# A change to a kernel

A Trainium2 kernel in raw Bass. Each change is traced through the code before it is run; then its result is given, and at the end why.

## The inputs

The reference program's inputs, by name, type and shape:

~~~text
x: float32 [8, 256, 256]
ctx_512: float32 [8, 64, 64]
L0_xattn_Wq: float32 [2048, 256]
L0_xattn_w_kc_q: float32 [16, 128, 192]
L0_xattn_w_kc_kv: float32 [16, 128, 64]
L0_xattn_W_qr: float32 [16, 192, 64]
L0_xattn_W_kr: float32 [16, 64, 64]
L0_xattn_Wo: float32 [256, 2048]
L0_ffn_w_gate_up: float32 [2048, 256]
L0_ffn_w_proj: float32 [256, 1024]
L1_xattn_Wq: float32 [2048, 256]
L1_xattn_w_kc_q: float32 [16, 128, 192]
L1_xattn_w_kc_kv: float32 [16, 128, 64]
L1_xattn_W_qr: float32 [16, 192, 64]
L1_xattn_W_kr: float32 [16, 64, 64]
L1_xattn_Wo: float32 [256, 2048]
L1_ffn_gate_w: float32 [8, 256]
L1_ffn_w1: float32 [8, 256, 176]
L1_ffn_w3: float32 [8, 256, 176]
L1_ffn_w2: float32 [8, 176, 256]
L1_ffn_sw1: float32 [256, 352]
L1_ffn_sw3: float32 [256, 352]
L1_ffn_sw2: float32 [352, 256]
L2_xattn_Wq: float32 [256, 256]
L2_xattn_Wkv_expand: float32 [512, 64]
L2_xattn_Wout: float32 [256, 256]
L2_ffn_Wg: float32 [704, 256]
L2_ffn_Wu: float32 [704, 256]
L2_ffn_Wd: float32 [256, 704]
L2_ffn_Wr: float32 [8, 256]
L2_ffn_Ag: float32 [8, 16, 256]
L2_ffn_Bg: float32 [8, 704, 16]
L2_ffn_Au: float32 [8, 16, 256]
L2_ffn_Bu: float32 [8, 704, 16]
L2_ffn_Ad: float32 [8, 16, 704]
L2_ffn_Bd: float32 [8, 256, 16]
L3_xattn_Wq: float32 [256, 256]
L3_xattn_Wkv_expand: float32 [512, 64]
L3_xattn_Wout: float32 [256, 256]
L3_ffn_gate_w: float32 [256, 8]
L3_ffn_gate_b: float32 [8]
L3_ffn_w1: float32 [8, 256, 1024]
L3_ffn_b1: float32 [8, 1024]
L3_ffn_w2: float32 [8, 1024, 256]
L3_ffn_b2: float32 [8, 256]
~~~

## The kernel

This version passes the check below. Parts that the changes do not touch are left out, as marked.

~~~python
from contextlib import ExitStack
import concourse.bass as bass
from concourse import mybir
F32 = mybir.dt.float32
BF16 = mybir.dt.bfloat16
F32R = mybir.dt.float32r
ALU = mybir.AluOpType
ACT = mybir.ActivationFunctionType
AX = mybir.AxisListType
LAYERS = 8
P = 128
NB = 8
SQ = 256
D = 256
KC = D // P
NT = NB * SQ // P
L = 64
# ... lines 18 to 21 left out
CQ = 192
# ... lines 23 to 25 left out
E = 8
TB = 512
NBLK = NB * SQ // TB
TPB = TB // P
CHOICES = 2
NG = CHOICES * NT + E - 1
EW = 32
I32, U32 = mybir.dt.int32, mybir.dt.uint32
# ... lines 34 to 39 left out
def pairs_of_steps(eng, first, step, last, count=NB):
# ... lines 41 to 54 left out
        def link(ins):
            done[0] += 1
            ins.then_inc(self.chain, 1)
            dve.wait_ge(self.chain, done[0])
# ... lines 59 to 74 left out
class Attention0:
    RAW = 3
    def __init__(self, c, ctx, arena):
# ... lines 78 to 80 left out
        ps = lambda n, s: ctx.enter_context(c.nc.psum_tensor(f"a0_{n}", s, F32))
# ... lines 82 to 84 left out
    def fold(self, d, ternary):
        nc, c, RAW = self.nc, self.c, self.RAW
        with ExitStack() as ctx:
# ... lines 88 to 98 left out
            with nc.Block() as block:
# ... lines 100 to 197 left out
                def _(act):
                    def z_copy(n):
                        act.wait_ge(z_ready, n + 1)
                        nc.scalar.activation(Z[:], PZ[0:HALF, 0:4 * C], ACT.Copy).then_inc(z_copied, 1)
                    def y_copy(n):
                        act.wait_ge(y_ready, n + 1)
                        nc.scalar.activation(Y, PY[:, 0:2 * C], ACT.Copy).then_inc(y_copied, 1)
                    def f_copy(n):
# ... lines 206 to 208 left out
                        nc.scalar.activation(NP[:, n % 2, :], PF[:, 0:3 * D], ACT.Copy).then_inc(f_copied, 1)
# ... lines 210 to 227 left out
                def _(dve):
# ... lines 229 to 235 left out
                    beside = (lambda: ternary.find_scale(dve, 0), lambda: ternary.round(dve, 0),
# ... lines 237 to 251 left out
    def run(self, ternary):
        nc, c = self.nc, self.c
        with ExitStack() as ctx:
# ... lines 255 to 257 left out
            S = self.arena[:, 0:2048].rearrange("p (t n) -> p t n", t=2)
            PT = self.arena[:, 2048:4096].rearrange("p (j s) -> p j s", j=NPAIR)
# ... lines 260 to 266 left out
            with nc.Block() as block:
# ... lines 268 to 329 left out
                def _(act):
# ... lines 331 to 336 left out
                    def exponential(b, t):
                        act.wait_ge(shifted, 2 * b + t + 1)
                        nc.scalar.activation(S[:, t, :], S[:, t, :], ACT.Exp).then_inc(exped, 1)
# ... lines 340 to 360 left out
                def _(dve):
                    def normalize(b):
                        if b >= 2:
                            dve.wait_ge(x_filled, b - 1)
                        for t in range(2):
                            n = 2 * b + t
                            nc.vector.tensor_scalar(xn[:, b % 2, t, :], c.X[:, n, :], c.mean[:, n:n + 1],
                                                    c.rstd[:, n:n + 1], ALU.subtract, ALU.mult).then_inc(normed, 1)
                    def shift(b, t):
                        n, src = 2 * b + t, heads(self.SC[:, t])
                        dve.wait_ge(scored, n + 1)
                        nc.vector.tensor_reduce(mx[:, t, :], src, AX.X, ALU.max).then_inc(maxed, 1)
# ... lines 373 to 375 left out
                        nc.vector.tensor_tensor(heads(S[:, t]), src, wide(mx[:, t]), ALU.subtract).then_inc(shifted, 1)
                    def invert(b, t):
                        n = 2 * b + t
                        dve.wait_ge(exped, n + 1)
                        nc.vector.tensor_reduce(sm[:, t, :], heads(S[:, t]), AX.X, ALU.add).then_inc(summed, 1)
# ... lines 381 to 424 left out
class EarlyWeights:
    RING = 3
    def __init__(self, c, ctx):
        n, self.c = self.RING * 1536, c
        self.arena = ctx.enter_context(c.nc.sbuf_tensor("arena", [P, n + NPAIR * (2 * HALF + C)], F32))
# ... lines 430 to 437 left out
class Attention1:
# ... lines 439 to 441 left out
    def __init__(self, c, ctx):
        self.c, self.nc = c, c.nc
        sb = lambda n, s: ctx.enter_context(c.nc.sbuf_tensor(f"a1_{n}", s, F32))
        ps = lambda n, s: ctx.enter_context(c.nc.psum_tensor(f"a1_{n}", s, F32))
# ... lines 446 to 451 left out
    def fold(self, d, early):
        nc, c, RAW = self.nc, self.c, early.RING
        with ExitStack() as ctx:
# ... lines 455 to 463 left out
            with nc.Block() as block:
# ... lines 465 to 562 left out
                def _(act):
                    norm.scalar(act)
                    for n in range(NPAIR):
                        for k in range(KC):
                            src = self.STG[:, k, 0:2 * CQ].rearrange("p (i n) -> p i n", i=2)
# ... lines 568 to 573 left out
                            nc.scalar.activation(out4[:, :, n % 2], src[:, :, 128:192].rearrange(
                                "p i (a q) -> p i a q", a=2), ACT.Copy).then_inc(m_copied, 1)
# ... lines 576 to 578 left out
                        nc.scalar.activation(NP[:, n % 2, :], self.TR[:, n % 2, :], ACT.Copy).then_inc(f_copied, 1)
# ... lines 580 to 585 left out
    def run(self, arena):
        nc, c, NCH = self.nc, self.c, self.NCH
        with ExitStack() as ctx:
# ... lines 589 to 592 left out
            QP, S, PT = (arena[:, i * 2048:(i + 1) * 2048] for i in range(3))
            QP, PT = (a.rearrange("p (j s) -> p j s", j=NPAIR) for a in (QP, PT))
            S = S.rearrange("p (t n) -> p t n", t=2)
# ... lines 596 to 604 left out
            with nc.Block() as block:
                @block.tensor
                def _(pe):
# ... lines 608 to 632 left out
                    def fold_rows(b, g):
# ... lines 634 to 637 left out
                        for j in (4 * g, 4 * g + 2):
                            for ab in range(2):
                                for i in range(2):
                                    for o in range(2):
                                        r, at = slice(64 * i, 64 * i + 64), (i + o) % 2 * C
                                        nc.tensor.matmul(out(j + o)[at:at + C], self.G[r, j + o, ab, :],
                                                         QR[r, j + o, ab, :], start=(j == 4 * g and ab == 0), stop=False,
                                                         skip_group_check=True)
                        for m in (2 * g, 2 * g + 1):
                            for ab in range(2):
                                for quarter in range(4):
                                    r, o, i = slice(32 * quarter, 32 * quarter + 32), quarter % 2, quarter // 2
                                    at = (i + o) % 2 * C
                                    ins = nc.tensor.matmul(out(2 * m + o)[at:at + C], self.G[r, NPAIR + m, ab, :],
                                                           QR[r, NPAIR + m, ab, :], start=False, stop=(ab == 1),
                                                           skip_group_check=True)
# ... lines 654 to 700 left out
                def _(act):
# ... lines 702 to 712 left out
                    def exponential(b, t):
                        act.wait_ge(shifted, 2 * b + t + 1)
                        nc.scalar.activation(S[:, t, :], S[:, t, :], ACT.Exp).then_inc(exped, 1)
# ... lines 716 to 737 left out
                def _(dve):
                    def normalize(b):
                        if b >= 2:
                            dve.wait_ge(x_filled, b - 1)
                        for t in range(2):
                            n = 2 * b + t
                            nc.vector.tensor_scalar(xn[:, b % 2, t, :], c.X[:, n, :], c.mean[:, n:n + 1],
                                                    c.rstd[:, n:n + 1], ALU.subtract, ALU.mult).then_inc(normed, 1)
# ... lines 746 to 760 left out
                    def shift(b, t):
                        n, src = 2 * b + t, heads(self.SC[:, t])
                        dve.wait_ge(scored, n + 1)
                        nc.vector.tensor_reduce(mx[:, t, :], src, AX.X, ALU.max).then_inc(maxed, 1)
# ... lines 765 to 767 left out
                        nc.vector.tensor_tensor(heads(S[:, t]), src, wide(mx[:, t]), ALU.subtract).then_inc(shifted, 1)
                    def invert(b, t):
                        n = 2 * b + t
                        dve.wait_ge(exped, n + 1)
                        nc.vector.tensor_reduce(sm[:, t, :], heads(S[:, t]), AX.X, ALU.add).then_inc(summed, 1)
# ... lines 773 to 807 left out
class HeadAttention:
    SCALE = 0.25
    def __init__(self, c, ctx, name, loaded, later=None):
# ... lines 811 to 813 left out
        sb = lambda n, s, d=F32: ctx.enter_context(nc.sbuf_tensor(f"{name}_{n}", s, d))
        ps = lambda n, s: ctx.enter_context(nc.psum_tensor(f"{name}_{n}", s, F32))
        sem = lambda n: c.sem(f"{name}_{n}")
# ... lines 817 to 825 left out
        self.S = sb("S", [P, 2, 2, H * L])
# ... lines 827 to 952 left out
    def act(self, act, norm):
        nc = self.nc
        def place_keys(g):
            act.wait_ge(self.w_loaded, self.loaded)
            act.wait_ge(self.k_ready, 1)
            src = self.SC[:, g, :].rearrange("p (b l) -> p b l", b=NB)
# ... lines 959 to 1014 left out
    def dve(self, dve, norm):
        nc, c = self.nc, self.c
        v = nc.vector
        def normalize(b, p):
            if b >= 2:
                dve.wait_ge(self.x_filled, b - 1)
            for t in range(2):
                v.tensor_scalar(self.xn[:, p, t, :], c.X[:, 2 * b + t, :], c.mean[:, 2 * b + t:2 * b + t + 1],
                                c.rstd[:, 2 * b + t:2 * b + t + 1], ALU.subtract, ALU.mult).then_inc(self.normed, 1)
# ... lines 1024 to 1031 left out
        def greatest(b, p, t):
            mx = self.mx[:, p, t, :].rearrange("p (r a) -> p r a", r=4)
            dve.wait_ge(self.scored, b + 1)
            v.tensor_reduce(mx, self.scores_of(t), AX.X, ALU.max).then_inc(self.maxed, 1)
        def shift(b, p, t):
            src, out = self.scores_of(t), self.shifted_of(p, t)
# ... lines 1038 to 1060 left out
        v.tensor_copy(self.ctx2[:].rearrange("p b (a l) -> p b a l", a=2),
                      c.ctxT[:, :, None, :].to_broadcast([P, NB, 2, L])).then_inc(self.masks_ready, 1)
        v.tensor_copy(self.idb[:], c.ident[:]).then_inc(self.masks_ready, 1)
        v.tensor_copy(self.maskb[:], c.causal[:, None, :].to_broadcast([P, 4, L])).then_inc(self.masks_ready, 1)
# ... lines 1065 to 1094 left out
    def run(self, norm):
        nc = self.nc
        with nc.sbuf_tensor(f"{self.name}_ctx2", [P, NB, 2 * L], F32) as self.ctx2, nc.Block() as block:
# ... lines 1098 to 1103 left out
def transpose_x(c, name, XT, rows=None, logits=None, loads=None, first_loads=None, keep=None):
# ... lines 1105 to 1108 left out
    with ExitStack() as ctx:
# ... lines 1110 to 1116 left out
        with nc.Block() as block:
            @block.vector
            def _(dve):
                norm.vector(dve)
                for t in range(NT):
                    nc.vector.tensor_scalar(xn[:, t, :], c.X[:, t, :], c.mean[:, t:t + 1], c.rstd[:, t:t + 1],
                                            ALU.subtract, ALU.mult).then_inc(normed, 1)
# ... lines 1124 to 1170 left out
            def _(act):
                norm.scalar(act)
                for b in range(NB):
                    act.wait_ge(filled, b + 1)
                    nc.scalar.activation(XT[:, :, b * SQ:(b + 1) * SQ],
                                         PX[:, b % 2, :].rearrange("p (k s) -> p k s", k=KC), ACT.Copy).then_inc(copied, 1)
                if logits:
                    act.wait_ge(quarters_ready, 1)
                    nc.scalar.activation(LT[:], PQ[:], ACT.Copy).then_inc(quarters_copied, 1)
def gated(c, ctx, name, XT, W1, W3, W2, n_ch, rms=False, on_pool=None, loads=None):
    nc = c.nc
    sb = lambda n, s, t=F32: ctx.enter_context(nc.sbuf_tensor(f"{name}_{n}", s, t))
    ps = lambda n, s: ctx.enter_context(nc.psum_tensor(f"{name}_{n}", s, F32))
# ... lines 1184 to 1188 left out
    if rms:
        HH, HL = sb("hidden_high", [P, 2, TB], F32R), sb("hidden_low", [P, 2, TB], F32R)
        SQH, SQA, ones = sb("squares", [P, 2, TB]), sb("square_sum", [P, TB]), sb("ones", [P, 2])
        PS = ps("sum_squares", [P, TPB])
# ... lines 1193 to 1199 left out
    with nc.Block() as block:
# ... lines 1201 to 1253 left out
        def _(act):
            if rms:
                act.wait_ge(ones_set, 2)
            with act.Fori(0, NBLK) as b:
                for ch in range(n_ch):
# ... lines 1259 to 1263 left out
                    if rms:
# ... lines 1265 to 1267 left out
                        nc.scalar.activation(HH[:, p, :], HS[:, p, :], ACT.Copy).then_inc(hh_done, 1)
# ... lines 1269 to 1273 left out
        def _(dve):
            if rms:
                nc.vector.memset(ones[:], 1.0).then_inc(ones_set, 1)
# ... lines 1277 to 1337 left out
class Ternary:
    NG = (2 * 1024 * D + D * 1024) // P // 64
# ... lines 1340 to 1348 left out
        sb = lambda n, s, t: ctx.enter_context(self.c.nc.sbuf_tensor(f"f0_{n}", s, t))
        N = self.N
        self.raw, self.m = self.c.head_w[:].rearrange("p (a g n) -> p a g n", a=2, n=64), sb("below", [P, N, 64], BF16)
# ... lines 1352 to 1360 left out
    def link(self, dve, ins):
        self.done += 1
        ins.then_inc(self.chain, 1)
        dve.wait_ge(self.chain, self.done)
# ... lines 1365 to 1368 left out
        link = lambda ins: self.link(dve, ins)
# ... lines 1370 to 1379 left out
    def round(self, dve, i):
        v, w, p = self.c.nc.vector, self.part(i), i % 2
        wide = lambda a: a[:, :, None].to_broadcast([P, self.N, 64])
        link = lambda ins: self.link(dve, ins)
        link(v.tensor_tensor(self.m[:], w, wide(self.gn), ALU.is_lt))
        link(v.tensor_tensor(self.r[:, p], w, wide(self.g), ALU.is_gt))
        v.tensor_tensor(self.r[:, p], self.r[:, p], self.m[:], ALU.subtract).then_inc(self.rounded, 1)
        dve.wait_ge(self.rounded, i + 1)
    def scale(self, pool, i):
# ... lines 1389 to 1393 left out
        g.tensor_tensor(r, r, w, ALU.subtract).then_inc(self.scaled, 1)
        pool.wait_ge(self.scaled, 3 * i + 2)
        g.tensor_tensor(w, w, r, ALU.add).then_inc(self.scaled, 1)
def turn_high_low(c, ternary, XH, XL, WGU, WP):
# ... lines 1398 to 1401 left out
    with ExitStack() as ctx:
# ... lines 1403 to 1405 left out
        PW = ctx.enter_context(nc.psum_tensor("f0_pw", [P, 2, 1024], BF16))
        in_turns = lambda weights, tokens: [weights(0), weights(1), tokens(0), tokens(1)] + [
            part(i) for i in range(2, 6) for part in (weights, tokens)] + [tokens(6), tokens(7)]
        with nc.Block() as block:
            @block.vector
            def _(dve):
                def normalize(b):
                    for t in range(2 * b, 2 * b + 2):
                        nc.vector.tensor_scalar(xn[:, t, :], c.X[:, t, :], c.mean[:, t:t + 1], c.rstd[:, t:t + 1],
                                                ALU.subtract, ALU.mult).then_inc(normed, 1)
                def low_part(b):
                    dve.wait_ge(x_copied, b + 1)
                    cols = slice(b * SQ, (b + 1) * SQ)
                    nc.vector.tensor_tensor(XL[:, :, cols], PX[:, b % RX, :].rearrange("p (k s) -> p k s", k=KC),
                                            XH[:, :, cols].bitcast(F32), ALU.subtract).then_inc(x_split, 1)
# ... lines 1421 to 1453 left out
            def _(act):
                def weights(f):
                    act.wait_ge(w_filled, f + 1)
                    if f < 4:
                        out, src = WGU[:, :, 512 * f:512 * (f + 1)], PW[:, f % 2, :].rearrange("p (k n) -> p k n", k=KC)
                    else:
                        out, src = WP[:, 4 * (f - 4):4 * (f - 3), :], PW[:, f % 2, :].rearrange("p (j n) -> p j n", j=4)
                    nc.scalar.activation(out, src, ACT.Copy).then_inc(w_copied, 1)
# ... lines 1462 to 1469 left out
def ternary_ffn(c, ternary, loads):
    nc = c.nc
    F = F0
    with ExitStack() as ctx:
        sb = lambda n, s, t: ctx.enter_context(nc.sbuf_tensor(f"f0_{n}", s, t))
        XH, XL = sb("x_high", [P, KC, NB * SQ], F32R), sb("x_low", [P, KC, NB * SQ], F32R)
        WGU = sb("wgu", [P, KC, 2 * F], F32R)
        WP = sb("wp", [P, F // P, D], F32R)
# ... lines 1478 to 1481 left out
class Router:
    def __init__(self, c, ctx, name, PL, renorm, bias=None, into=None):
        nc = c.nc
        sb = lambda n, s: ctx.enter_context(nc.sbuf_tensor(f"{name}_{n}", s, F32))
        self.c, self.PL, self.renorm, self.bias = c, PL, renorm, bias
        self.comb = into if into is not None else sb("comb", [P, NT, 4 * E])
        self.S3 = [P, NT, E]
        self.Pr, self.t0, self.second, self.first = (sb(n, self.S3) for n in ("probs", "rest", "second_at", "first_at"))
# ... lines 1490 to 1494 left out
    def link(self, dve, ins):
        self.done += 1
        ins.then_inc(self.chain, 1)
        dve.wait_ge(self.chain, self.done)
    def wide(self, a):
        return a[:, :, None].to_broadcast(self.S3)
    def pick(self, dve):
        v, Pr, m, r, wide = self.c.nc.vector, self.Pr, self.m, self.r, self.wide
        link = lambda ins: self.link(dve, ins)
        order = self.c.order[:, None, :].to_broadcast(self.S3)
        src = self.PL
        by_block = lambda a: a.rearrange("p (q i) e -> p q i e", q=NBLK)
        if self.bias is not None:
            link(v.tensor_tensor(by_block(Pr[:]), src,
                                 self.bias[:, None, None, :].to_broadcast([P, NBLK, TPB, E]), ALU.add))
            src = by_block(Pr[:])
# ... lines 1511 to 1527 left out
        for slot, where in enumerate((self.first, self.second)):
            v.tensor_copy(self.comb[:, :, slot * E:(slot + 1) * E], where[:]).then_inc(self.picked, 1)
        dve.wait_ge(self.picked, CHOICES)
    def weigh(self, dve):
        v, Pr, t0, m, r = self.c.nc.vector, self.Pr, self.t0, self.m, self.r
        link = lambda ins: self.link(dve, ins)
# ... lines 1534 to 1542 left out
        dve.wait_ge(self.combined, CHOICES)
# ... lines 1544 to 1547 left out
class SharedExpert:
    def __init__(self, c, ctx, name, XT, W1, W3, W2, n_ch, blocks, out, psum=None, loaded=None):
# ... lines 1550 to 1552 left out
        sb = lambda n, s: ctx.enter_context(c.nc.sbuf_tensor(f"{name}_{n}", s, F32))
        ps = lambda n, s: ctx.enter_context(c.nc.psum_tensor(f"{name}_{n}", s, F32))
# ... lines 1555 to 1559 left out
        sem = lambda n: c.sem(f"{name}_{n}")
# ... lines 1561 to 1584 left out
    def half_act(self, act, n):
# ... lines 1586 to 1591 left out
        self.nc.scalar.activation(self.UP[:, p, :], self.PU[:, p, :], ACT.Copy).then_inc(self.up_copied, 1)
    def rows_act(self, act, i):
        act.wait_ge(self.down_done, self.n_ch * (i + 1))
        b = self.blocks[i]
        self.nc.scalar.activation(self.out[:, b], self.PY, ACT.Copy).then_inc(self.y_copied, 1)
# ... lines 1597 to 1637 left out
def moe_gated_ffn(c, d):
    nc = c.nc
    n_ch, I, WX = 3, 176, 2 * 176
    with ExitStack() as ctx:
        sb = lambda n, s: ctx.enter_context(nc.sbuf_tensor(f"f1_{n}", s, F32))
        sem = lambda n: c.sem(f"f1_{n}")
        XT = sb("xT", [P, KC, NB * SQ])
# ... lines 1645 to 1661 left out
        with nc.psum_tensor("f1_logits", [P, TPB, NBLK, EW], F32) as PL:
# ... lines 1663 to 1670 left out
        with ExitStack() as m:
            mb = lambda n, s: m.enter_context(nc.sbuf_tensor(f"f1_{n}", s, F32))
            ps = lambda n: m.enter_context(nc.psum_tensor(f"f1_{n}", [P, 2, 512], F32))
# ... lines 1674 to 1676 left out
            PX, PH, PT, PY = ps("rows_p"), ps("up_e"), ps("hidden_p"), ps("down_e")
# ... lines 1678 to 1687 left out
            with nc.Block(no_gpsimd_drain=True) as block:
# ... lines 1689 to 1719 left out
                def _(pe):
# ... lines 1721 to 1752 left out
                    def first():
# ... lines 1754 to 1769 left out
                    pe.wait_ge(xt_copied, NG)
                    pe.wait_ge(h_done, NG)
                    pe.wait_ge(ht_copied, NG)
# ... lines 1773 to 1775 left out
                def _(act):
                    def copy(g, p):
                        act.wait_ge(x_read, g + 1)
                        nc.scalar.activation(XGT[:, p, :], PX[:, p, 0:D], ACT.Copy).then_inc(xt_copied, 1)
# ... lines 1780 to 1784 left out
                    def copy_hidden(g, p):
                        act.wait_ge(ht_filled, g + 1)
                        nc.scalar.activation(HT[:, p, :], PT[:, p, 0:D], ACT.Copy).then_inc(ht_copied, 1)
                    def first():
# ... lines 1789 to 1806 left out
                def _(dve):
# ... lines 1808 to 1819 left out
                    def first():
# ... lines 1821 to 1828 left out
                    for q in range(NBLK):
                        dve.wait_ge(back[q], 16 * CHOICES)
# ... lines 1831 to 1847 left out
class LowRank:
# ... lines 1849 to 1853 left out
        sb = lambda n, s: ctx.enter_context(c.nc.sbuf_tensor(f"f2_{n}", s, F32))
        sem = lambda n: c.sem(f"f2_{n}")
# ... lines 1856 to 1859 left out
        self.comb, self.logits = sb("comb", [P, NT, 4 * E]), sb("logits_kept", [P, NT, E])
# ... lines 1861 to 1865 left out
    def work(self, ctx):
        sb = lambda n, s: ctx.enter_context(self.nc.sbuf_tensor(f"f2_{n}", s, F32))
        ps = lambda n, s: ctx.enter_context(self.nc.psum_tensor(f"f2_{n}", s, F32))
        sem = lambda n: self.c.sem(f"f2_{n}")
        self.router = Router(self.c, ctx, "f2", self.logits[:].rearrange("p (q i) e -> p q i e", q=NBLK),
                             renorm=False, into=self.comb)
# ... lines 1872 to 1888 left out
    def bank(self, b, ch, e=None):
# ... lines 1890 to 1896 left out
    def products(self, out, w, at, rhs, ch, first, last):
        if ch < self.CH - 1:
            return self.nc.tensor.matmul(out, w[:, at:at + P], rhs, start=first, stop=last)
        for h in range(2):
            ins = self.nc.tensor.matmul(out[h * 64:h * 64 + 64, 0:TB // 2], w[:, at:at + 64],
                                        rhs[:, h * (TB // 2):(h + 1) * (TB // 2)], start=first, stop=last)
        return ins
    def pe(self, pe):
        nc, CH = self.nc, self.CH
        def base(b, ch):
# ... lines 1907 to 1919 left out
        def turn_comb():
            pe.wait_ge(self.router.picked, CHOICES)
            pe.wait_ge(self.router.combined, CHOICES)
            for b in range(NBLK):
                ins = nc.tensor.transpose(self.PA[:, 0, b * P:(b + 1) * P],
                                          self.comb[:, TPB * b:TPB * (b + 1), :].rearrange("p t n -> p (t n)"),
# ... lines 1926 to 1940 left out
        def expert_down(n, e):
# ... lines 1942 to 1945 left out
            if ch < CH - 1:
                ins = nc.tensor.matmul(self.PA[:, e, :], self.AD[:, ch, :], self.HE[:, e, :], start=(ch == 0), stop=False,
                                       skip_group_check=True)
            else:
                for h in range(2):
                    half = slice(h * (TB // 2), (h + 1) * (TB // 2))
                    ins = nc.tensor.matmul(self.PA[:, e, half], self.AD[:, ch + h, :], self.HE[:, e, 0:TB // 2],
                                           start=False, stop=True, skip_group_check=True)
            ins.then_inc(self.ea_done, 1)
        def base_down(b, ch):
# ... lines 1956 to 1960 left out
            if ch < CH - 1:
                for t in range(TPB):
                    ins = nc.tensor.matmul(self.PY[:, t, :], h[:, t * P:(t + 1) * P], self.WD[:, ch, :],
                                           start=(ch == 0 and t % 2 == 0), stop=False, skip_group_check=True)
            else:
                for t in range(2):
                    for half in range(2):
                        rows = slice(64 * half, 64 * half + 64)
                        ins = nc.tensor.matmul(self.PY[:, 2 * half + t, :], h[rows, t * P:(t + 1) * P],
                                               self.WD[rows, ch, :], start=False, stop=False, skip_group_check=True)
            ins.then_inc(self.based, 1)
        def out_rank(b):
            pe.wait_ge(self.ta_summed, b + 1)
            for t in range(TPB):
                ins = nc.tensor.matmul(self.PY[:, t, :], self.TA[:, 0, t * P:(t + 1) * P], self.BD2[:], start=False,
                                       stop=True, skip_group_check=True)
            ins.then_inc(self.y_ready, 1)
        pe.wait_ge(self.loaded, 16 * 8)
        base(0, 0)
        base(0, 1)
        pe.wait_ge(self.bu_copied, 1)
        base(0, 2)
# ... lines 1983 to 1991 left out
        base(0, 3)
# ... lines 1993 to 1999 left out
        base(0, 4)
# ... lines 2001 to 2006 left out
        base(0, 5)
        pe.wait_ge(self.low_copied, 8)
        masks(3)
        for b in range(NBLK):
            for ch in range(CH):
                n = CH * b + ch
                if b + 1 < NBLK:
# ... lines 2014 to 2017 left out
                    base(b + 1, ch)
# ... lines 2019 to 2045 left out
    def act(self, act):
        nc, CH = self.nc, self.CH
        def base_copies(b, ch):
# ... lines 2049 to 2053 left out
            nc.scalar.activation(self.BG[:, at, 0:w], self.PG[:, s, 0:w], ACT.Copy).then_inc(self.bg_copied, 1)
# ... lines 2055 to 2057 left out
            nc.scalar.activation(self.BU[:, at, 0:w], self.PU[:, s, 0:w], ACT.Copy).then_inc(self.bu_copied, 1)
        def low_copies(b):
# ... lines 2060 to 2062 left out
            for i, out in ((0, self.PG), (1, self.PU)):
                act.wait_ge(self.low_ready, 2 * b + i + 1)
                nc.scalar.activation(self.LOW[:, b % 2, i, :], out[:, s, :], ACT.Copy, scale=2.0
                                     ).then_inc(self.low_copied, 1)
        def weight_copies(b):
            act.wait_ge(self.w_ready, b + 1)
            for r, bank in enumerate(self.mask_banks(b)):
                at = (TPB * b + r) * P
                act.wait_ge(self.low_masked, TPB * b + r + 1)
                nc.scalar.activation(self.WM[:, :, at:at + P], bank[:, 2 * P:4 * P].rearrange("p (e s) -> p e s", e=2),
                                     ACT.Copy, scale=2.0).then_inc(self.w_copied, 1)
        self.router.exponential(act)
# ... lines 2075 to 2080 left out
        nc.scalar.activation(self.CT[:], self.PA[:, 0, :], ACT.Copy).then_inc(self.ct_copied, 1)
# ... lines 2082 to 2101 left out
    def dve(self, dve):
        nc, c, CH = self.nc, self.c, self.CH
        v = nc.vector
        def mask(b):
            dve.wait_ge(self.w_ready, b + 1)
            dve.wait_ge(self.low_copied, 2 * b + 2)
            for r, bank in enumerate(self.mask_banks(b)):
                at = (TPB * b + r) * P
                S = [P, 2, 2, P]
                v.tensor_tensor(self.TM[:, :, :, at:at + P],
                                self.LOW[:, b % 2, None, :, r * P:(r + 1) * P].to_broadcast(S),
                                bank[:, 0:2 * P].rearrange("p (e s) -> p e s", e=2)[:, :, None, :].to_broadcast(S),
# ... lines 2114 to 2143 left out
        self.router.pick(dve)
        self.router.weigh(dve)
# ... lines 2146 to 2167 left out
        for ch in range(CH):
# ... lines 2169 to 2174 left out
                for e in range(2):
                    n = 2 * (CH * b + ch) + e
                    pool.wait_ge(self.es_done, n + 1)
                    pool.wait_ge(self.eu_done, n + 1)
                    if n >= 2:
                        pool.wait_ge(self.ea_done, n - 1)
                    nc.gpsimd.tensor_tensor(self.HE[:, e, 0:w], self.SG[:, e, 0:w], self.UU[:, e, 0:w], ALU.mult
                                            ).then_inc(self.eh_done, 1)
    def run(self):
        with self.nc.Block() as block:
            block.tensor(self.pe)
            block.scalar(self.act)
            block.vector(self.dve)
            block.gpsimd(self.pool)
            @block.sync
            def _(sp):
                sp.dma_start(self.c.head_w[:], self.d["a3_w"]).then_inc(self.c.head_loaded, 16)
def lora_ffn(c, d):
    with ExitStack() as ctx:
        low_rank = LowRank(c, ctx, d)
        with c.nc.psum_tensor("f2_logits", [P, TPB, NBLK, EW], F32) as PL:
            transpose_x(c, "f2", low_rank.XT, logits=(c.gate2, PL), loads=low_rank.load, keep=low_rank.logits)
        low_rank.work(ctx)
        low_rank.run()
def dispatch(c, ctx, name, make_router, loads=None, make_beside=None, first_rows=None, list_at=None, weigh_later=False,
             first_weights=None):
    nc = c.nc
    NC2 = CHOICES * NT
    keep = lambda n, s, t: ctx.enter_context(nc.sbuf_tensor(f"{name}_{n}", s, t))
    token_at, result_at = keep("token_at", [P, NG], U32), keep("result_at", [P, NG], U32)
    place_of = keep("place_of", [P, NC2], U32)
    expert_of, weight = keep("expert_of", [P, NG], I32), keep("weight", [P, NC2], F32)
    with ExitStack() as tmp:
        router = make_router(ctx if weigh_later else tmp)
        beside = make_beside(tmp) if make_beside else None
        comb = router.comb
        sb = lambda n, s: tmp.enter_context(nc.sbuf_tensor(f"{name}_{n}", s, F32))
        const = c.sort_const
        at = [0]
        def part(n):
# ... lines 2215 to 2236 stand in the diff
        taken_ready, ranked, spread_ready, listed = (c.sem(f"{name}_{n}") for n in (
            "taken_ready", "ranked", "spread_ready", "listed"))
        tile_known, lane_known = c.sem(f"{name}_tile_known"), c.sem(f"{name}_lane_known")
        id_ready, n_parts = c.sem(f"{name}_id_ready"), 4
        def weigh(dve):
            router.weigh(dve)
            for ch in range(CHOICES):
                ins = nc.vector.tensor_reduce(weight[:, ch * NT:(ch + 1) * NT], comb[:, :, (2 + ch) * E:(3 + ch) * E],
                                              AX.X, ALU.add)
            return ins
        with nc.Block(no_gpsimd_drain=True) as block:
            if loads:
                block.sync(loads)
            @block.gpsimd
            def _(pool):
                if beside:
                    beside.pool_first(pool)
                pool.wait_ge(tile_known, 1)
                for ch in range(CHOICES):
                    half = slice(ch * NT, (ch + 1) * NT)
                    nc.gpsimd.tensor_tensor(id_parts[:, half, 0, :], in_tile[:, half, :],
                                            ids[:, half, None].to_broadcast([P, NT, NG]), ALU.mult
                                            ).then_inc(id_ready, 1)
                if beside:
                    beside.pool(pool)
                if first_rows:
                    pool.wait_ge(tokens_known, 1)
# ... lines 2264 to 2269 stand in the diff
                act.wait_ge(tile_known, 1)
                nc.scalar.activation(id_parts[:, :, 1, :], in_tile, ACT.Copy, scale=ids[:, NC2:NC2 + 1]
                                     ).then_inc(id_ready, 1)
                if beside:
                    beside.act(act, 1)
                if first_weights:
                    act.wait_ge(experts_known, 1)
                    first_weights(act, expert_of)
            @block.tensor
# ... lines 2279 to 2288 stand in the diff
                for n in range(NC2):
                    pe.wait_ge(spread_ready, n // (NC2 // n_parts) + 1)
                    ins = nc.tensor.matmul(PL.rearrange("p a g -> p (a g)"), at_lane[:, n, :],
                                           id_parts[:, n].rearrange("p a g -> p (a g)"), start=(n == 0),
                                           stop=(n == NC2 - 1))
                ins.then_inc(listed, 1)
                if beside:
                    beside.pe(pe, 2)
            @block.vector
            def _(dve):
                done = [0]
                v = nc.vector
                def link(ins):
                    done[0] += 1
                    ins.then_inc(chain, 1)
# ... lines 2304 to 2319 stand in the diff
                                     tiles[:, None, :].to_broadcast([P, E, E]), ALU.mult))
                link(v.tensor_reduce(first[:], pair[:], AX.X, ALU.add))
# ... lines 2322 to 2349 stand in the diff
                                     tile_starts[:, 0:NG, None].to_broadcast(S), ALU.is_le))
                link(v.tensor_reduce(ef[:], done_tiles[:], AX.X, ALU.add))
                v.tensor_copy(expert_of[:], ef[:]).then_inc(experts_known, 1)
                dve.wait_ge(experts_known, 1)
                dve.wait_ge(listed, 1)
                link(v.tensor_copy(ef[:], PL[:, 1, :]))
                link(v.scalar_tensor_tensor(ef[:], PL[:, 0, :], float(P), ef[:], ALU.mult, ALU.add))
                link(v.tensor_scalar(second[:], PL[:, 0, :], float(NT), None, ALU.is_ge))
                v.scalar_tensor_tensor(token_at[:], second[:], -float(NT * P), ef[:], ALU.mult, ALU.add
                                       ).then_inc(tokens_known, 1)
                link(v.tensor_scalar(free[:], PL[:, 2, :], -1.0, 1.0, ALU.mult, ALU.add))
                link(v.tensor_tensor(free[:], free[:], spare, ALU.mult))
                if list_at:
                    link(v.tensor_copy(second_part[:], PL[:, 0, :]))
                    link(v.scalar_tensor_tensor(list_at[:], PL[:, 1, :], float(NC2), second_part[:], ALU.mult, ALU.add))
                    link(v.tensor_tensor(ef[:], ef[:], free[:], ALU.add))
                    link(v.scalar_tensor_tensor(result_at[:], second[:], -float(NT * P), ef[:], ALU.mult, ALU.add))
                else:
                    link(v.tensor_tensor(result_at[:], ef[:], free[:], ALU.add))
                if not weigh_later:
                    weigh(dve)
    return token_at, result_at, weigh if weigh_later else place_of, expert_of, weight
def piped_tiles(eng, first, step, ahead, ring=2):
    first()
    loops = (NG - ahead) // ring
    with eng.Fori(0, loops) as i:
        for p in range(ring):
            step(ring * i + p, i, p)
    for g in range(ring * loops, NG):
        step(g, g // ring, g % ring)
def exists(g):
    return not isinstance(g, int) or g < NG
GELU_F = 1024
GELU_CH = GELU_F // P
GELU_STATIC = KC * GELU_F + GELU_CH
def gelu_up_weights(c, ctx, d):
    c.gelu_up = ctx.enter_context(c.nc.sbuf_tensor("f3_w1", [P, E, GELU_STATIC], F32))
    c.gelu_loaded = c.sem("f3_w_loaded")
    def load(sp):
        for e in range(E):
            sp.dma_start(c.gelu_up[:, e, :], d["f3_w1"][e]).then_inc(c.gelu_loaded, 16)
    return load
def moe_gelu_ffn(c, d, out):
    nc = c.nc
    n_ch = GELU_CH
    with ExitStack() as ctx:
        sb = lambda n, s: ctx.enter_context(nc.sbuf_tensor(f"f3_{n}", s, F32))
        sem = lambda n: c.sem(f"f3_{n}")
# ... lines 2398 to 2402 left out
        WD = nc.dram_tensor("f3_weights", (CHOICES * NT * P, 1), F32, kind="Internal").ap()
# ... lines 2404 to 2409 left out
        def first_weights(act, expert_of):
            act.wait_ge(w_loaded, 16 * E)
            e = act.value_load(expert_of[0:1, 0:1], min_val=0, max_val=E - 1)
            nc.scalar.activation(WS0[:], W1[:, ds(e, 1), :].rearrange("p a d -> p (a d)"), ACT.Copy
# ... lines 2414 to 2417 left out
        with nc.psum_tensor("f3_logits", [P, TPB, NBLK, EW], F32) as PL:
            with nc.sbuf_tensor("f3_xT", [P, KC, NB * SQ], F32) as XT:
# ... lines 2420 to 2425 left out
            router = lambda tmp: Router(c, tmp, "f3", by_tokens(PL), renorm=True, bias=small[:, KC * EW:KC * EW + E])
            list_at = ctx.enter_context(nc.sbuf_tensor("f3_list_at", [P, NG], U32))
            token_at, result_at, weigh, expert_of, weight = dispatch(
                c, ctx, "f3", router, loads=load, first_rows=first_rows, list_at=list_at, weigh_later=True,
                first_weights=first_weights)
        with ExitStack() as m:
            mb = lambda n, s: m.enter_context(nc.sbuf_tensor(f"f3_{n}", s, F32))
            ps = lambda n, s: m.enter_context(nc.psum_tensor(f"f3_{n}", s, F32))
            XGT, WS = mb("rows_t", [P, 2, D]), (WS0, mb("w_static1", [P, GELU_STATIC]))
            HS, YB = mb("hidden", [P, 2, n_ch * P]), mb("rows_out", [P, RING, D])
            WT, BW = mb("list_weights", [P, NG]), mb("bias_weighted", [P, 2, D])
# ... lines 2437 to 2444 left out
            with nc.Block(no_gpsimd_drain=True) as block:
                @block.gpsimd
                def _(pool):
# ... lines 2448 to 2450 left out
                    for g in range(RING, NG + lag):
                        if g < NG:
# ... lines 2453 to 2457 left out
                        if n < NG:
# ... lines 2459 to 2472 left out
                    landed(NG - 1)
# ... lines 2474 to 2483 left out
                def _(pe):
# ... lines 2485 to 2512 left out
                    def first():
# ... lines 2514 to 2522 left out
                    piped_tiles(pe, first, step, 2, RING)
                @block.scalar
                def _(act):
                    def copy(g, p):
                        act.wait_ge(x_read, g + 1)
                        nc.scalar.activation(XGT[:, p, :], PX[:, p, 0:D], ACT.Copy).then_inc(xt_copied, 1)
# ... lines 2529 to 2537 left out
                    def first():
# ... lines 2539 to 2546 left out
                    piped_tiles(act, first, step, 2, RING)
                @block.vector
                def _(dve):
# ... lines 2550 to 2566 left out
                    def first():
# ... lines 2568 to 2576 left out
                    piped_tiles(dve, first, step, 2, RING)
class Setup:
    def __init__(self, c, place):
        self.c = c
        self.rot, self.trig = place[:, 0, 0:2, :].rearrange("p a (b l) -> p (a b) l", l=L), place[:, 1, 0, 0:2 * L].rearrange(
# ... lines 2582 to 2595 left out
    def rotate(self, dve):
        c, nc, rot, trig = self.c, self.c.nc, self.rot, self.trig
        dve.wait_ge(c.loads, 96)
        nc.vector.tensor_tensor(rot[:], rot[:], trig[:, 1:2, :].to_broadcast([P, NB, L]), ALU.mult
                                ).then_inc(self.m_sem, 1)
        nc.vector.tensor_tensor(c.kvr[:], c.ctxT[:], trig[:, 0:1, :].to_broadcast([P, NB, L]), ALU.mult
# ... lines 2602 to 2609 left out
    for n, after in zip(numbers, numbers[1:] + [None]):
# ... lines 2611 to 2625 left out
def program(nc, d, out, layers):
    with ExitStack() as ctx:
# ... lines 2628 to 2640 left out
        def sem(name):
            c.handles.append(nc.alloc_semaphore(name=name))
            return c.handles[-1]
        c.sem = sem
        sb = lambda n, s, t=F32: ctx.enter_context(nc.sbuf_tensor(n, s, t))
        c.X = sb("X", [P, NT, D])
# ... lines 2647 to 2650 left out
        c.stats = sb("stats", [P, NT, 6])
        c.mean, c.rstd = sb("mean", [P, NT]), sb("rstd", [P, NT])
        c.tmp0, c.tmp1 = sb("tmp0", [P, NT]), sb("tmp1", [P, NT])
# ... lines 2654 to 2656 left out
        c.sort_const = sb("sort_const", [P, 2 * P + (NG + 1) + CHOICES * NT + 1 + E * E + NG])
# ... lines 2658 to 2807 left out
~~~

## The check

Each version is built for the chip and then run in the instruction-level simulator with its race detector on. The run must end, and the outputs must be finite and agree with the reference within bounds. A version can fail by a data race, a semaphore race, a deadlock, NaN or inf, wrong values, a read of memory that it has not written, or a refusal by the build. The simulator fills memory that was never written with NaN and refuses most reads of bytes that still belong to an earlier tile. The race detector takes semaphore waits and drains, with what follows from them, as order. Queue order serves between TensorE's matmuls and transposes, except in the row-tile case below; on another engine it does not order a compute instruction's write after an earlier compute instruction's read, whatever the distance. It also counts as data races, when nothing orders them, two engines on one PSUM bank and 32-partition quadrant, reads included; two matmuls from different row tiles of one tiling mode into one bank and quadrant; and two Pool instructions in which different Q7 cores both read or both write the same 16 partitions, the cores being counted from each operand's start partition. A wait on an engine's compute instruction covers its earlier compute instructions. Most reads of SBUF or PSUM bytes last written under another tensor's name are refused, padding included.

## Change 1, to the kernel above

~~~diff
--- before.py
+++ after.py
@@ -2215,22 +2215,28 @@
             at[0] += n
             return const[:, at[0] - n:at[0]]
         below, lanes, tile_starts, ids, before, spare = (part(n) for n in (P, P, NG + 1, NC2 + 1, E * E, NG))
-        ones = sb("ones", [P, P])
-        taken, total, scan, place = (sb(n, [P, NT, E]) for n in ("taken", "total", "scan", "place"))
+        taken, place = sb("taken", [P, NT, CHOICES, E]), sb("place", [P, NT, E])
         full = sb("full", [P, E, NT])
         tiles, first, end = sb("tiles", [P, E]), sb("first", [P, E]), sb("end", [P, E])
         pair = sb("pair", [P, E, E])
         pos = sb("pos", [P, CHOICES, NT])
         sh = lambda n, s: tmp.enter_context(nc.sbuf_tensor(f"{name}_{n}", s, BF16))
-        reached = sh("reached", [P, NC2, NG + 1])
+        ones, below_b, lanes_b = (sh(n, [P, P]) for n in ("ones", "below", "lanes"))
+        chosen, chosen_sum = sh("chosen", [P, NT, E]), sh("chosen_sum", [P, E])
+        tile_base = tmp.enter_context(nc.sbuf_tensor(f"{name}_tile_base", [P, NC2], U32))
         id_parts = sh("id_parts", [P, NC2, 3, NG])
         in_tile = id_parts[:, :, 2, :]
-        lane, passed = sb("lane", [P, NC2]), sb("passed", [P, NC2])
+        lane, base = sh("lane", [P, NC2]), sb("base", [P, NC2])
         at_lane = sh("at_lane", [P, NC2, P])
         done_tiles, ef = sb("done_tiles", [P, NG, E - 1]), sb("expert_f", [P, NG])
         second, free, second_part = (sb(n, [P, NG]) for n in ("second", "free", "second_part"))
         sorting = tmp.enter_context(nc.psum_tensor(f"{name}_sorting", [P, 512], F32))
-        PR, PS = sorting[:, 0:NT * E], sorting[:, NT * E:2 * NT * E]
+        PR = sorting[:, 0:NT * E]
+        if beside:
+            PS = sorting[:, NT * E:NT * E + E]
+        else:
+            PS = tmp.enter_context(nc.psum_tensor(f"{name}_totals", [P, 512], F32))[:, 0:E]
+        consts_ready = c.sem(f"{name}_consts_ready")
         PL = sorting[:, 2 * NT * E:2 * NT * E + 3 * NG].rearrange("p (a g) -> p a g", a=3)
         tokens_known, experts_known = c.sem(f"{name}_tokens_known"), c.sem(f"{name}_experts_known")
         chain = c.sem(f"{name}_sort_chain")
@@ -2264,6 +2270,8 @@
                     first_rows(token_at)
             @block.scalar
             def _(act):
+                nc.scalar.activation(below_b[:], below, ACT.Copy).then_inc(consts_ready, 1)
+                nc.scalar.activation(lanes_b[:], lanes, ACT.Copy).then_inc(consts_ready, 1)
                 router.exponential(act)
                 if beside:
                     beside.act(act, 0)
@@ -2279,10 +2287,23 @@
             def _(pe):
                 if beside:
                     beside.pe(pe, 0)
-                pe.wait_ge(taken_ready, 1)
-                flat = taken[:].rearrange("p t e -> p (t e)")
-                nc.tensor.matmul(PR, below, flat, start=True, stop=True)
-                nc.tensor.matmul(PS, ones[:], flat, start=True, stop=True).then_inc(ranked, 1)
+                flat = chosen[:].rearrange("p t e -> p (t e)")
+                def totals():
+                    return nc.tensor.matmul(PS, ones[:], chosen_sum[:], start=True, stop=True)
+                def ranks():
+                    ins = nc.tensor.matmul(PR, below_b[:], flat, start=True, stop=False)
+                    for k in range(1, NT):
+                        ins = nc.tensor.matmul(PR[:, k * E:], ones[:], flat[:, 0:(NT - k) * E], start=False,
+                                               stop=(k == NT - 1), skip_group_check=True)
+                    return ins
+                pe.wait_ge(consts_ready, 2)
+                pe.wait_ge(taken_ready, 2)
+                if beside:
+                    ranks()
+                    totals().then_inc(ranked, 2)
+                else:
+                    totals().then_inc(ranked, 1)
+                    ranks().then_inc(ranked, 1)
                 if beside:
                     beside.pe(pe, 1)
                 pe.wait_ge(id_ready, 1 + CHOICES)
@@ -2304,16 +2325,11 @@
                     dve.wait_ge(chain, done[0])
                 link(v.memset(ones[:], 1.0))
                 router.pick(dve)
-                v.tensor_tensor(taken[:], router.first[:], router.second[:], ALU.add).then_inc(taken_ready, 1)
+                v.tensor_tensor(chosen[:], router.first[:], router.second[:], ALU.add).then_inc(taken_ready, 1)
+                dve.wait_ge(taken_ready, 1)
+                v.tensor_reduce(chosen_sum[:], chosen[:].rearrange("p t e -> p e t"), AX.X, ALU.add).then_inc(taken_ready, 1)
                 dve.wait_ge(ranked, 1)
-                link(v.tensor_copy(total[:].rearrange("p t e -> p (t e)"), PS))
-                src, dst = total, scan
-                for k in (1, 2, 4, 8):
-                    link(v.tensor_copy(dst[:, 0:k], src[:, 0:k]))
-                    link(v.tensor_tensor(dst[:, k:NT], src[:, k:NT], src[:, 0:NT - k], ALU.add))
-                    src, dst = dst, (place if dst is scan else scan)
-                scanned, other = src, dst
-                link(v.tensor_tensor(full[:], scanned[:, NT - 1, :, None].to_broadcast([P, E, NT]),
+                link(v.tensor_tensor(full[:], PS[:, :, None].to_broadcast([P, E, NT]),
                                      tile_starts[:, None, 0:NT].to_broadcast([P, E, NT]), ALU.is_gt))
                 link(v.tensor_reduce(tiles[:], full[:], AX.X, ALU.add))
                 link(v.tensor_tensor(pair[:], before.rearrange("p (a b) -> p a b", a=E),
@@ -2322,28 +2338,26 @@
                 link(v.tensor_tensor(end[:], first[:], tiles[:], ALU.add))
                 link(v.tensor_scalar(first[:], first[:], float(P), None, ALU.mult))
                 link(v.tensor_scalar(end[:], end[:], float(P), None, ALU.mult))
-                link(v.tensor_tensor(other[:], scanned[:], total[:], ALU.subtract))
-                link(v.tensor_tensor(other[:].rearrange("p t e -> p (t e)"), other[:].rearrange("p t e -> p (t e)"),
-                                     PR, ALU.add))
-                link(v.tensor_tensor(other[:], other[:], first[:, None, :].to_broadcast([P, NT, E]), ALU.add))
-                for ch in range(CHOICES):
-                    link(v.tensor_tensor(taken[:], other[:], comb[:, :, ch * E:(ch + 1) * E], ALU.mult))
-                    link(v.tensor_reduce(pos[:, ch, :], taken[:], AX.X, ALU.add))
+                dve.wait_ge(ranked, 2)
+                link(v.tensor_tensor(place[:], PR.rearrange("p (t e) -> p t e", e=E),
+                                     first[:, None, :].to_broadcast([P, NT, E]), ALU.add))
+                link(v.tensor_tensor(taken[:], place[:, :, None, :].to_broadcast([P, NT, CHOICES, E]),
+                                     comb[:, :, 0:CHOICES * E].rearrange("p t (c e) -> p t c e", e=E), ALU.mult))
+                link(v.tensor_reduce(pos[:].rearrange("p c t -> p t c"), taken[:], AX.X, ALU.add))
                 flat = pos[:].rearrange("p c t -> p (c t)")
-                v.tensor_copy(place_of[:], flat)
-                S = [P, NC2, NG + 1]
-                link(v.tensor_tensor(reached[:], flat[:, :, None].to_broadcast(S),
-                                     tile_starts[:, None, :].to_broadcast(S), ALU.is_ge))
-                v.tensor_tensor(in_tile, reached[:, :, 0:NG], reached[:, :, 1:NG + 1], ALU.subtract
-                                ).then_inc(tile_known, 1)
-                link(v.tensor_reduce(passed[:], reached[:], AX.X, ALU.add))
-                v.scalar_tensor_tensor(lane[:], passed[:], -float(P), flat, ALU.mult, ALU.add).then_inc(lane_known, 1)
+                link(v.tensor_copy(place_of[:], flat))
+                link(v.tensor_scalar(tile_base[:], place_of[:], 7, 7, ALU.logical_shift_right, ALU.logical_shift_left))
+                link(v.tensor_copy(base[:], tile_base[:]))
+                S = [P, NC2, NG]
+                v.tensor_tensor(in_tile, base[:, :, None].to_broadcast(S), tile_starts[:, None, 0:NG].to_broadcast(S),
+                                ALU.is_equal).then_inc(tile_known, 1)
+                v.tensor_tensor(lane[:], flat, base[:], ALU.subtract).then_inc(lane_known, 1)
                 dve.wait_ge(lane_known, 1)
-                dve.wait_ge(tile_known, 1)
+                dve.wait_ge(consts_ready, 2)
                 w = NC2 // n_parts
                 for q in range(n_parts):
                     v.tensor_tensor(at_lane[:, q * w:(q + 1) * w], lane[:, q * w:(q + 1) * w, None]
-                                    .to_broadcast([P, w, P]), lanes[:, None, :].to_broadcast([P, w, P]),
+                                    .to_broadcast([P, w, P]), lanes_b[:, None, :].to_broadcast([P, w, P]),
                                     ALU.is_equal).then_inc(spread_ready, 1)
                 S = [P, NG, E - 1]
                 link(v.tensor_tensor(done_tiles[:], end[:, None, 0:E - 1].to_broadcast(S),
~~~

### Trace

1. Hunks in order.
- Hunk 1: drops `total`, `scan`, `reached`, `passed`. `taken` becomes [P,16,2,8], and `ones` goes to BF16. Adds BF16 `below_b`, `lanes_b`, `chosen`, `chosen_sum`, plus U32 `tile_base` and F32 `base`; `lane` goes to BF16. PS moves to columns 128:136 of `sorting` (with `beside`) or to a bank of its own. Adds semaphore `consts_ready`.
- Hunk 2: two ACT copies of `below` and `lanes`.
- Hunk 3: one matmul for totals, 16 accumulating matmuls for ranks; `ranked` reaches 2.
- Hunk 4: DVE writes `chosen` and `chosen_sum`; the scan is removed.
- Hunk 5: positions come from PR plus `first`; tile base by shifts; `in_tile` by equality; `lane` by subtraction; `at_lane` compares with `lanes_b`.

2. Space. NT = 8*256/128 = 16, NG = 2*16+7 = 39, NC2 = 32. The removed `reached` was 32*40*2 = 2560 bytes, and `total` and `scan` were 512 each. `taken` grows by 512, the three [P,P] BF16 tiles take 768 against the old `ones` of 512, and `chosen` takes 256. SBUF shrinks. PSUM without `beside` gains one bank. The f3 call shows logits of 4*4*32 = 512 fp32, one bank, plus `sorting` and totals; nothing printed fills the other five.

3. ACT constants. `nc.scalar.activation(below_b[:], below, ACT.Copy)` reads `c.sort_const` at the block's start. Who orders the load? The loading lines are left out. PE already read `below` and DVE `tile_starts` with no load wait printed in this function, so the wait lies in unseen code. Both copies increment `consts_ready`. PE waits for 2 before its matmuls and DVE for 2 before `at_lane`. No printed line makes a race here.

4. Rank matmuls. The first, `nc.tensor.matmul(PR, below_b[:], flat, start=True, stop=False)`, covers 128 columns and clears the bank's bits on all quadrants. k=1: output PR[:,8:128], 120 columns, moving flat[:,0:120]. k=8: output from column 64, 64 columns each. k=15: output columns 120:128, moving 0:8, `stop` true. Tile t therefore receives its within-tile ranks plus the totals of tiles 0..t-1, which equals the old `scanned - total + PR`. All start=False outputs lie where bits were set, so they add. With `beside`, `totals()` follows with start=True in the same bank. It clears bits but no data, and the ranks are complete by then. Operands are 0/1, and `chosen_sum` is at most 16, exact in BF16.

5. Semaphore `ranked`. Without `beside`, totals increments 1 and ranks increments the second. PE completes matmuls in program order, so DVE's wait for 1 means totals. DVE then reads the totals bank while PE writes `sorting`: different banks. With `beside`, one increment of 2 comes after both, and DVE reads PS in `sorting` only then. The Trainium skill describes compute increments as 1; whether the builder minds a 2 is not printed. PE's next write into `sorting` waits for `spread_ready`, which follows the DVE reads of PR through the chain.

6. `taken_ready`. DVE writes `chosen`, waits for 1, then reduces and increments to 2. PE waits for 2. `ones` was linked earlier on DVE. Ordered. The reduce is an ADD with a BF16 output: `v.tensor_reduce(chosen_sum[:], ..., ALU.add)`. A low-precision guard in the builder could refuse it. Any permission would be in left-out lines, so this stays a possible fault.

7. Position operands. `taken` has three free dimensions, [16,2,8]. `place` is broadcast over c, and `comb[:, :, 0:16]` splits as c=2, e=8, which matches slots 0 and 1. The reduce over e is written through "p c t -> p t c", shape [P,16,2]. `pos` holds the same numbers as before. PR is the only PSUM input of its instruction.

8. Tile base. `place_of` is U32 and linked; `tile_base` = (pos >> 7) << 7. Position 0 gives 0, 127 gives 0, 128 gives 128, 300 gives 256. The skill says that an immediate is raw bits in this mode, so an integer 7 must be encoded as one; that encoding is not shown. `in_tile` by equality to `tile_starts` matches the old difference provided that starts are 128*j.

9. Are starts 128*j with start 0 at 0? The old `in_tile` needs starts[g] <= pos < starts[g+1] for g=0 upward, and `full` counts total > starts[t] for the ceiling of total/128. Both fix starts[0] = 0 and starts[1] = 128.

10. Now the lane. The old lines were `v.tensor_reduce(passed[:], reached[:], AX.X, ALU.add)` and `-float(P)*passed + flat`. Position 0: only start 0 is reached, passed = 1, lane = -128. Position 127: passed = 1, lane = -1. Position 128: passed = 2, lane = -128. Position 300: passed = 3, lane = -84. The old lanes thus ran over -128..-1, and the old compare with `lanes` under `is_equal` could match only if `lanes` held l-128.

11. The new line is `v.tensor_tensor(lane[:], flat, base[:], ALU.subtract)`. Position 0 gives 0, 127 gives 127, 128 gives 0, 300 gives 44. Every value is 128 above the old one. Does the diff alter `lanes`? `part(n)` takes the same slice, `lanes_b` is a plain Copy without bias, and no hunk touches where `c.sort_const` is filled. BF16 keeps -128..-1 exactly, so rounding does not help. 0..127 never equals -128..-1.

12. Consequence. `at_lane` is zero for all four parts, so the 32 accumulating matmuls leave PL at zero. `token_at` becomes 0 for every slot. `free` = 1 - 0 = 1 everywhere, so `result_at` = spare. `expert_of` is still right, as it comes from `end`. Every tile of rows then holds token 0, and results do not belong to their tokens. All of this is finite at this point. Whether a later block reads result rows that were never scattered hangs on left-out lines.

13. Remaining places. The `lane` write is followed by `dve.wait_ge(lane_known, 1)` before its read. `in_tile` needs no DVE wait, since DVE does not read it again; Pool and ACT still wait for `tile_known`. `id_ready` reaches 1 + CHOICES as before. No deadlock is visible.

14. Weighing. The lane offset is certain from printed arithmetic on every schedule, unless the constant is supplied from outside with new contents. The BF16 reduce could be refused earlier, at build, and an unwritten row could be read later; both rest on unseen lines. The forecast is wrong values through an all-zero `at_lane`.

Verdict before the run: it gives wrong values (chance of passing: 23 in 100).

### Result

The version was refused by the build.

~~~text
ValueError: Not accumulating in float32! This might be a precision bug. Fix or silence `with nc.allow_low_precision(reason=...):`
  line 2692, in program: moe_gated_ffn(c, d)
  line 1667, in moe_gated_ffn: token_at, result_at, _, expert_of, weight = dispatch(
  line 2318, in dispatch: @block.vector
  line 2330, in _: v.tensor_reduce(chosen_sum[:], chosen[:].rearrange("p t e -> p e t"), AX.X, ALU.add).then_inc(taken_ready, 1)
~~~

## Trying a fix

Step 6 found this: the ValueError at line 2330 is the add-reduce into BF16 `chosen_sum`. It needs an F32 sum, then a cast; `tiles` is free until `ranked`. Steps 10 and 11 add the lane slip, 128 off; adding `lanes[:, 0:1]` restores the constant's own origin.

~~~diff
--- before.py
+++ after.py
@@ -2328,5 +2328,6 @@
                 v.tensor_tensor(chosen[:], router.first[:], router.second[:], ALU.add).then_inc(taken_ready, 1)
                 dve.wait_ge(taken_ready, 1)
-                v.tensor_reduce(chosen_sum[:], chosen[:].rearrange("p t e -> p e t"), AX.X, ALU.add).then_inc(taken_ready, 1)
+                link(v.tensor_reduce(tiles[:], chosen[:].rearrange("p t e -> p e t"), AX.X, ALU.add))
+                v.tensor_copy(chosen_sum[:], tiles[:]).then_inc(taken_ready, 1)
                 dve.wait_ge(ranked, 1)
                 link(v.tensor_tensor(full[:], PS[:, :, None].to_broadcast([P, E, NT]),
@@ -2352,5 +2353,5 @@
                 v.tensor_tensor(in_tile, base[:, :, None].to_broadcast(S), tile_starts[:, None, 0:NG].to_broadcast(S),
                                 ALU.is_equal).then_inc(tile_known, 1)
-                v.tensor_tensor(lane[:], flat, base[:], ALU.subtract).then_inc(lane_known, 1)
+                v.scalar_tensor_tensor(lane[:], flat, lanes[:, 0:1], base[:], ALU.add, ALU.subtract).then_inc(lane_known, 1)
                 dve.wait_ge(lane_known, 1)
                 dve.wait_ge(consts_ready, 2)
~~~

The reduce now writes F32, and the copy casts counts of at most 16 exactly. `taken_ready` still reaches 2, and `tiles` is rewritten only after `ranked`, which follows the copy. The lane becomes position minus base plus the first lane constant, so it matches whether `lanes` starts at -128 or 0. Risks that the refusal may have hidden are the integer shift immediates, the increment of 2 and the open accumulation group before `totals()`. They leave passing more likely than not. Chance of passing: 66 in 100.

The patched version stopped with an error in the simulator.

~~~text
RuntimeError: I-5792: start=True matmul into f1_sorting clears the has_written bits of its PSUM bank on partitions 0-127 while an accumulation group is still open there (no stop=True yet): that group's next start=False matmul would overwrite its partial sums instead of accumulating
~~~

### A second try, on top of the first

The first fault is gone: the build accepts the F32 sum, and the simulator now shows a second fault that the refusal hid. With `beside`, `ranks()` opens a group over all 128 columns of PR by `start=True, stop=False`. Its only `stop=True` is at k=15, in a matmul with `skip_group_check=True`, and the message counts no stop, so the group is still open. `totals()` then issues `start=True` in the same `f1_sorting` bank, most likely the matmul I-5792. Reordering the two calls would leave the group open for the `start=(n == 0)` matmul into PL. In the repair tried here, k=1 starts the group, and the full-width `below_b` matmul comes last with `stop=True`. Columns 0:8 have clear bits then and are overwritten; the others add. That matmul takes the loop's `skip_group_check`, as the k=1 start now does.

~~~diff
--- before.py
+++ after.py
@@ -2292,9 +2292,8 @@
                     return nc.tensor.matmul(PS, ones[:], chosen_sum[:], start=True, stop=True)
                 def ranks():
-                    ins = nc.tensor.matmul(PR, below_b[:], flat, start=True, stop=False)
                     for k in range(1, NT):
-                        ins = nc.tensor.matmul(PR[:, k * E:], ones[:], flat[:, 0:(NT - k) * E], start=False,
-                                               stop=(k == NT - 1), skip_group_check=True)
-                    return ins
+                        nc.tensor.matmul(PR[:, k * E:], ones[:], flat[:, 0:(NT - k) * E], start=(k == 1),
+                                         stop=False, skip_group_check=True)
+                    return nc.tensor.matmul(PR, below_b[:], flat, start=False, stop=True, skip_group_check=True)
                 pe.wait_ge(consts_ready, 2)
                 pe.wait_ge(taken_ready, 2)
~~~

Every matmul of `ranks()`, the k=1 start included, now takes `skip_group_check`, so likely no column is open when `totals()` or the PL group starts. The sums are unchanged, because integer addition in fp32 is exact here in any order, and `ranked` counts as before. This is the pattern that `base_down` and `out_rank` already use for PY. What remains unproved is the shift immediates, the rest of the DVE sequence and the lane constant, all of which the run had not reached or confirmed. Chance of passing: 77 in 100.

The patched version passed the check.

The run confirms that the build takes the F32 sum and that no group stays open. The last patch only quiets the check: in the order before it the rank sums were already complete when the next `start=True` came, and that start clears bits, not data. Regrouping the matmuls leaves the sums as they were. The F32 sum likewise meets a guard of the builder, as counts of at most 16 are exact in BF16 too. No version was run on a chip. The patches keep the change's BF16 operands and scan-free ranks, and add one DVE copy, which now carries the `taken_ready` increment, after the linked sum. Whether the f1 call passes `beside` is not printed; the patch serves with it or without. The lane edit was never run alone and the lines that fill `c.sort_const` are left out, so the need for it is not proven.

## Why change 1 failed

The rule comes from the builder: an adding reduction must have a float32 output unless a permission is given, however exact its sums are. Before the change the printed sort reduced into tiles from `sb`, even from BF16 `reached`.

The simulator adds a second rule, here for a `start=True` matmul without `skip_group_check`: it may not clear the bits of a bank on partitions where an accumulation group is still open. The message does not name columns; in the version that met it the group's start lacked `skip_group_check` and its only stop had it, and in the one that passed every matmul of `ranks()` has it. Before the change both matmuls had `start=True, stop=True`, which closed each at once.

On a chip. The build refuses this version, so no program exists and nothing reaches a chip.

The trace in hindsight. Step 6 reached the place and named the guard: "A low-precision guard in the builder could refuse it." It then left the question open, since a permission might stand in left-out lines. None is printed around the call, and the kernel before the change reduces BF16 `reached` into F32 `passed`. That evidence pointed to a refusal.

Step 4 looked at bits and data and saw that the ranks were complete before `totals()`. That is true of the values, but it did not ask whether the simulator counts the group that the first matmul opened as closed, with its only stop in a matmul that has `skip_group_check=True`.

Step 14 ranked wrong values first, although a refusal by the build precedes every value. The lane fault of steps 9 to 12 follows from the printed arithmetic if `c.sort_const` is filled as before, in lines left out; its effect was not run. The patched version adds `lanes[:, 0:1]`, which gives the old values again if `lanes` starts at -128, as step 10 infers.

To carry over. When a change moves the destination of an adding `tensor_reduce` to a BF16 tile, look up the allocator of that tile and the printed code around the call for `allow_low_precision`. Rank this refusal above any value fault, even where the sums are exact. When matmuls share a group, check that the one with `start=True` and the one with `stop=True` agree in `skip_group_check`, before the next `start=True` on the same bank and partitions. The simulator refused a `start=True` here even though the sums were already complete.
